# First-layer sender gather: ten tiles moved from GpSimd indirect DMAs to row-by-row Sync DMAs

A Trainium2 kernel in raw Bass, reviewed for correctness before it was run.

## The reference

~~~python
import numpy as np
import jax
import jax.numpy as jnp
def _softmax(x, axis=-1):
    return jax.nn.softmax(x, axis=axis)
def _gelu(x):
    return jax.nn.gelu(x, approximate=True)
def _silu(x):
    return jax.nn.silu(x)
def _sigmoid(x):
    return jax.nn.sigmoid(x)
def _layernorm(x, axis=-1, eps=1e-05):
    m = jnp.mean(x, axis=axis, keepdims=True)
    v = jnp.var(x, axis=axis, keepdims=True)
    return (x - m) / jnp.sqrt(v + eps)
def _scatter_add(tgt, idx, src, axis=0):
    return tgt.at[idx].add(src)
def _segment_sum(src, seg, n):
    return jax.ops.segment_sum(src, seg, n)
kernel_name = 'mk_gnn_preln_d2_gnn_r8_42a9e3'
def setup_inputs(seed: int=0):
    np.random.seed(seed)
    _w = jnp.asarray
    def _rec_inputs():
        import jax
        import jax.numpy as jnp
        _gk = jax.random.key(seed)
        x = -0.000202 + 1 * jax.random.normal(jax.random.fold_in(_gk, 1), (6250, 128), jnp.float32)
        _s = jax.random.randint(jax.random.fold_in(_gk, 2), (50000,), 0, 6250, jnp.int32)
        _d = jax.random.randint(jax.random.fold_in(_gk, 3), (50000,), 0, 6250, jnp.int32)
        _loop = jnp.arange(6250, dtype=jnp.int32)
        src = jnp.concatenate([_s, _d, _loop])
        dst = jnp.concatenate([_d, _s, _loop])
        _o = jnp.argsort(dst, stable=True)
        src = src[_o]
        dst = dst[_o]
        edge_attr_64 = 0.000102155 + 1.00015 * jax.random.normal(jax.random.fold_in(_gk, 12), (106250, 64), jnp.float32)
        edge_weight = jax.random.uniform(jax.random.fold_in(_gk, 14), (106250,), jnp.float32, 0.0, 0.999999)
        return (x, src, dst, edge_attr_64, edge_weight)
    x, src, dst, edge_attr_64, edge_weight = _rec_inputs()
    def _L0_gnn_setup():
        import jax, jax.numpy as jnp
        import numpy as np
        N, E, F_IN, H, C = (6250, 100000, 128, 4, 32)
        NEG_SLOPE = 0.2
        key = jax.random.key(seed)
        k1, k2, k3, k4, k5, k6, k7 = jax.random.split(key, 7)
        nodes = jax.random.normal(k1, (N, F_IN), dtype=jnp.float32)
        senders = jax.random.randint(k2, (E,), 0, N, dtype=jnp.int32)
        receivers = jax.random.randint(k3, (E,), 0, N, dtype=jnp.int32)
        W = jax.random.normal(k4, (F_IN, H * C), dtype=jnp.float32) / np.sqrt(F_IN)
        b_lin = jnp.zeros((H * C,), dtype=jnp.float32)
        alpha = jax.random.normal(k5, (1, H, 2 * C), dtype=jnp.float32)
        bias = jnp.zeros((H * C,), dtype=jnp.float32)
        return {'nodes': nodes, 'senders': senders, 'receivers': receivers, 'W': W, 'b_lin': b_lin, 'alpha': alpha, 'bias': bias}
    _L0_gnn_all = _L0_gnn_setup()
    _L0_gnn_in = {k: v for k, v in _L0_gnn_all.items() if k in ('W', 'b_lin', 'alpha', 'bias')}
    del _L0_gnn_all
    def _L1_gnn_setup():
        import jax, jax.numpy as jnp
        import numpy as np
        N_NODES = 12500
        N_EDGES = 62500
        IN_CH = 128
        EDGE_CH = 64
        def _glorot(key, shape):
            fan_in, fan_out = (shape[0], shape[1])
            lim = (6.0 / (fan_in + fan_out)) ** 0.5
            return jax.random.uniform(key, shape, jnp.float32, -lim, lim)
        key = jax.random.key(seed)
        ks = jax.random.split(key, 14)
        x = jax.random.normal(ks[0], (N_NODES, IN_CH), jnp.float32)
        edge_index = jax.random.randint(ks[1], (2, N_EDGES), 0, N_NODES, jnp.int64)
        edge_attr = jax.random.normal(ks[2], (N_EDGES, EDGE_CH), jnp.float32)
        timestamps = jax.random.uniform(ks[3], (N_EDGES,), jnp.float32)
        We1 = _glorot(ks[4], (EDGE_CH, 2 * EDGE_CH))
        be1 = jnp.zeros((2 * EDGE_CH,), jnp.float32)
        We2 = _glorot(ks[5], (2 * EDGE_CH, IN_CH))
        be2 = jnp.zeros((IN_CH,), jnp.float32)
        Wt = _glorot(ks[6], (1, IN_CH))
        bt = jnp.zeros((IN_CH,), jnp.float32)
        Wn1 = _glorot(ks[7], (2 * IN_CH, IN_CH))
        bn1 = jnp.zeros((IN_CH,), jnp.float32)
        Wn2 = _glorot(ks[8], (IN_CH, IN_CH))
        bn2 = jnp.zeros((IN_CH,), jnp.float32)
        return {'x': x, 'edge_index': edge_index, 'edge_attr': edge_attr, 'timestamps': timestamps, 'We1': We1, 'be1': be1, 'We2': We2, 'be2': be2, 'Wt': Wt, 'bt': bt, 'Wn1': Wn1, 'bn1': bn1, 'Wn2': Wn2, 'bn2': bn2}
    _L1_gnn_all = _L1_gnn_setup()
    _L1_gnn_in = {k: v for k, v in _L1_gnn_all.items() if k in ('We1', 'be1', 'We2', 'be2', 'Wt', 'bt', 'Wn1', 'bn1', 'Wn2', 'bn2')}
    del _L1_gnn_all
    return {'x': x, 'src': src, 'dst': dst, 'edge_attr_64': edge_attr_64, 'edge_weight': edge_weight, 'L0_gnn_W': _L0_gnn_in['W'], 'L0_gnn_b_lin': _L0_gnn_in['b_lin'], 'L0_gnn_alpha': _L0_gnn_in['alpha'], 'L0_gnn_bias': _L0_gnn_in['bias'], 'L1_gnn_We1': _L1_gnn_in['We1'], 'L1_gnn_be1': _L1_gnn_in['be1'], 'L1_gnn_We2': _L1_gnn_in['We2'], 'L1_gnn_be2': _L1_gnn_in['be2'], 'L1_gnn_Wt': _L1_gnn_in['Wt'], 'L1_gnn_bt': _L1_gnn_in['bt'], 'L1_gnn_Wn1': _L1_gnn_in['Wn1'], 'L1_gnn_bn1': _L1_gnn_in['bn1'], 'L1_gnn_Wn2': _L1_gnn_in['Wn2'], 'L1_gnn_bn2': _L1_gnn_in['bn2']}
def reference(x, src, dst, edge_attr_64, edge_weight, L0_gnn_W, L0_gnn_b_lin, L0_gnn_alpha, L0_gnn_bias, L1_gnn_We1, L1_gnn_be1, L1_gnn_We2, L1_gnn_be2, L1_gnn_Wt, L1_gnn_bt, L1_gnn_Wn1, L1_gnn_bn1, L1_gnn_Wn2, L1_gnn_bn2):
    import jax
    import jax.numpy as jnp
    def _L0_gnn_ref(nodes, senders, receivers, W, b_lin, alpha, bias):
        import jax, jax.numpy as jnp
        import numpy as np
        N, E, F_IN, H, C = (6250, 100000, 128, 4, 32)
        NEG_SLOPE = 0.2
        n = nodes.shape[0]
        x = nodes @ W + b_lin
        loop = jnp.arange(n, dtype=senders.dtype)
        snd = jnp.concatenate([senders, loop])
        rcv = jnp.concatenate([receivers, loop])
        sent = x[snd]
        recvd = x[rcv]
        feat = jnp.concatenate([sent, recvd], axis=1).reshape(-1, H, 2 * C)
        logits = jnp.sum(feat * alpha, axis=-1)
        logits = jax.nn.leaky_relu(logits, negative_slope=NEG_SLOPE)
        seg_max = jax.ops.segment_max(logits, rcv, num_segments=n)
        e = jnp.exp(logits - seg_max[rcv])
        denom = jax.ops.segment_sum(e, rcv, num_segments=n)
        att = e / denom[rcv]
        msgs = att[:, :, None] * sent.reshape(-1, H, C)
        out = jax.ops.segment_sum(msgs, rcv, num_segments=n)
        out = out.reshape(-1, H * C)
        out = out + bias
        return out
    def _L1_gnn_ref(x, edge_index, edge_attr, timestamps, We1, be1, We2, be2, Wt, bt, Wn1, bn1, Wn2, bn2):
        import jax, jax.numpy as jnp
        import numpy as np
        N_NODES = 12500
        N_EDGES = 62500
        IN_CH = 128
        EDGE_CH = 64
        def _glorot(key, shape):
            fan_in, fan_out = (shape[0], shape[1])
            lim = (6.0 / (fan_in + fan_out)) ** 0.5
            return jax.random.uniform(key, shape, jnp.float32, -lim, lim)
        ts = timestamps[:, None]
        ef = jax.nn.relu(edge_attr @ We1 + be1) @ We2 + be2
        tw = jax.nn.sigmoid(ts @ Wt + bt)
        ef = ef * tw
        row, col = (edge_index[0], edge_index[1])
        combined = jnp.concatenate([x[row], ef], axis=1)
        msg = jax.nn.relu(combined @ Wn1 + bn1) @ Wn2 + bn2
        out = jax.ops.segment_sum(msg, col, num_segments=x.shape[0])
        return out + x
    edge_index = jnp.stack([src, dst])
    h = jnp.maximum(_layernorm(x, axis=-1), 0.0)
    x = x + _L0_gnn_ref(h, src, dst, L0_gnn_W, L0_gnn_b_lin, L0_gnn_alpha, L0_gnn_bias)
    h = jnp.maximum(_layernorm(x, axis=-1), 0.0)
    x = x + _L1_gnn_ref(h, edge_index, edge_attr_64, edge_weight, L1_gnn_We1, L1_gnn_be1, L1_gnn_We2, L1_gnn_be2, L1_gnn_Wt, L1_gnn_bt, L1_gnn_Wn1, L1_gnn_bn1, L1_gnn_Wn2, L1_gnn_bn2)
    return x
_drawn_inputs = setup_inputs
def setup_inputs(seed=0):
    import zlib
    import numpy as np
    out = dict(_drawn_inputs(seed))
    spreads = {'L0_gnn_b_lin': (0.0, 0.1),
     'L0_gnn_bias': (0.0, 0.1),
     'L1_gnn_be1': (0.0, 0.32),
     'L1_gnn_be2': (0.0, 0.1),
     'L1_gnn_bt': (0.0, 0.64),
     'L1_gnn_bn1': (0.0, 0.1),
     'L1_gnn_bn2': (0.0, 0.1)}
    factors = {'edge_weight': 8.0, 'L1_gnn_Wt': 6.954}
    for name, (base, spread) in spreads.items():
        noise = np.random.default_rng([zlib.crc32(name.encode()), seed]).standard_normal(out[name].shape)
        drawn = base * np.exp(spread * noise) if base else spread * noise
        out[name] = jnp.asarray(drawn.astype(out[name].dtype))
    for name, factor in factors.items():
        out[name] = (out[name] * factor).astype(out[name].dtype)
    return out
~~~

## The kernel before

This version passed the check below.

Parts that the change does not touch are left out, as marked.

~~~python
from contextlib import ExitStack
import concourse.bass as bass
from concourse import mybir
from concourse.alu_op_type import AluOpType as ALU
P = 128
N = 6250
E = 106250
CH = 128
EC = 64
HEADS = 4
HC = CH // HEADS
SH = 2
NB = (N + P - 1) // P
NPAD = NB * P
CB = 7
CHUNKS = NB // CB
UB = 4
UNITS = -(-NB // UB)
EARLY = 3
TG = 4
GE = TG * P
RG = 8
HALF = RG // 2
GROUPS = -(-E // (GE * RG)) * RG
TILES = GROUPS * TG
ROUNDS = GROUPS // RG
EPAD = TILES * P
RT = RG * TG
ACCW = (N + P + P - 1) // P * P
BIG = 1.0e38
EPS = 1e-5
LCOL = 5
RW = CH + SH
Q4 = P // TG
RING = 3 * RG
SPAN_SIZES = [HALF] + [RG] * (ROUNDS - 1) + [HALF]
SPANS = [(sum(SPAN_SIZES[:r]), z) for r, z in enumerate(SPAN_SIZES)]
TURNS = len(SPANS)
assert sum(SPAN_SIZES) == GROUPS and all(z % HALF == 0 for z in SPAN_SIZES)
def gnn_layers(nc, a, out, table1, table2):
    fp32, bf16, i32 = mybir.dt.float32, mybir.dt.bfloat16, mybir.dt.int32
    ACT = mybir.ActivationFunctionType
    AX = mybir.AxisListType
    ds = bass.ds
    ctx = ExitStack()
    with ctx:
        ctx.enter_context(nc.allow_non_contiguous_dma(reason="columns of 128 numbers"))
        def sb(name, shape, dt=fp32, st=ctx):
            return st.enter_context(nc.sbuf_tensor(name, shape, dt))
        def sem(name):
            return ctx.enter_context(nc.semaphore(name))
        pair = [ctx.enter_context(nc.psum_tensor(f"pair{n}", [P, 2, 512], fp32)) for n in range(2)]
        upper = [ctx.enter_context(nc.psum_tensor(f"bank{n}", [P, 512], fp32)) for n in range(4, 8)]
        bank = [pair[n // 2][:, n % 2, :] for n in range(4)] + [b[:, :] for b in upper]
        both_sums = [pair[n][:, :, :] for n in range(2)]
        row_sums = [bank[0], bank[2]]
        stat_sums = [bank[1], bank[3]]
        x_rows = sb("x_rows", [P, NB, CH])
        feat = sb("feat", [P, NB, RW])
        logit = sb("logit", [P, NB, HEADS])
# ... lines 61 to 76 left out
        gathered = [sem(f"gathered{k}") for k in range(RG)]
        def first_nodes(dve, regs, i, h):
            dve.load(regs, dst_first[0:1, ds(i * RT + h * HALF * TG, HALF * TG)])
            return [dve.snap(r, min_val=0, max_val=N) for r in regs]
# ... lines 81 to 83 left out
        with ExitStack() as st:
# ... lines 85 to 110 left out
            with nc.Block() as block:
                @block.sync
                def _(sp):
# ... lines 114 to 124 left out
                    sp.dma_start(dst_first[:, :], a["dst_first"]).then_inc(first_in, 16)
                    sp.dma_start(index[:, :], a["src_tile"]).then_inc(idx_in, 16)
                    sp.dma_start(dst_int[:, :], a["dst_tile"]).then_inc(dst_in, 16)
                    sp.dma_start(first_all[:, :], a["dst_first"].rearrange("o t -> (o t)").partition_broadcast(P)).then_inc(dst_in, 16)
# ... lines 129 to 136 left out
                @block.gpsimd
                def _(gp):
                    gp.iota(iota_int[:, :], pattern=[[1, P]], base=0, channel_multiplier=0).then_inc(iota_done, 1)
                    gp.iota(iota_cint[:, :], pattern=[[1, 1]], base=0, channel_multiplier=1).then_inc(iota_done, 1)
                    gp.memset(ident[:, :], 0.0).then_inc(sel_done, 1)
                    gp.wait_ge(sel_done, 1)
                    gp.affine_select(out=ident[:, :], in_=ident[:, :], compare_op=ALU.not_equal, fill=1.0, base=0,
                                     pattern=[[-1, P]], channel_multiplier=1).then_inc(sel_done, 1)
                    gp.memset(eps_col[:, :], EPS).then_inc(sel_done, 1)
                    gp.memset(alpha_bd[:, :], 0.0).then_inc(const_set, 1)
                    for c in range(CHUNKS):
                        blk = slice(c * CB, (c + 1) * CB)
                        gp.wait_ge(mean_done, c + 1)
                        if c >= 3:
                            gp.wait_ge(relu_done, CB * (c - 2))
                        gp.tensor_tensor(centred[:, c % 3], x_rows[:, blk, :], nmean[:, blk].unsqueeze(2).broadcast_to([P, CB, CH]),
                                         ALU.add).then_inc(centred_done, 1)
                    gp.memset(acc[:, :], 0.0).then_inc(zero_done, 1)
                    gp.memset(acc_w[:, :], 0.0).then_inc(zero_done, 1)
                    gp.wait_ge(zero_done, 2)
                @block.scalar
                def _(act):
# ... lines 159 to 174 left out
                    act.wait_ge(w_t, 1)
                    act.copy(w0_t[:, :], bank[0][:, 0:P]).then_inc(w_tc, 1)
                    act.wait_ge(wa_done, 1)
                    act.copy(w0_ext[:, 0:CH], w0[:, :]).then_inc(wa_copied, 1)
                    act.copy(w0_ext[:, CH:CH + HEADS], bank[1][:, 0:HEADS]).then_inc(wa_copied, 1)
                    act.copy(bias_ext[:, CH:CH + HEADS], bank[1][:, 8:8 + HEADS]).then_inc(ba_ready, 1)
                    def normalize(c):
                        act.wait_ge(norm_done, c + 1)
# ... lines 183 to 187 left out
                    def keep(c):
                        act.wait_ge(turned, c + 1)
                        if c >= 2:
                            act.wait_ge(projected, c - 1)
                        act.copy(feats_t[:, c % 2, 0:4 * P], bank[2][:, :]).then_inc(copied, 1)
                        act.copy(feats_t[:, c % 2, 4 * P:], bank[3][:, 0:3 * P]).then_inc(copied, 1)
                    for s in range(CHUNKS + 1):
                        if s + 1 < CHUNKS:
# ... lines 196 to 202 left out
                def _(dve):
# ... lines 204 to 211 left out
                    def mean(c):
                        blk = slice(c * CB, (c + 1) * CB)
                        dve.wait_ge(x_in[c], 16)
                        link(dve.tensor_reduce(sums[:, blk], x_rows[:, blk, :], AX.X, ALU.add))
                        dve.tensor_scalar(nmean[:, blk], sums[:, blk], -1.0 / CH, None, ALU.mult).then_inc(mean_done, 1)
                    def scale(c):
                        blk = slice(c * CB, (c + 1) * CB)
# ... lines 219 to 255 left out
                def _(pe):
# ... lines 257 to 260 left out
                    pe.matmul(bank[1][:, 0:HEADS], w0_t[:, :], alpha_bd[:, :], start=True, stop=True)
                    pe.matmul(bank[1][:, 8:8 + HEADS], blin_rep[:, :], alpha_bd[:, :], start=True, stop=True).then_inc(wa_done, 1)
                    def turn(c):
                        pe.wait_ge(relu_done, CB * (c + 1))
                        if c >= 1:
                            pe.wait_ge(copied, 2 * c)
                        for b in range(CB):
                            last = pe.transpose(bank[2 + b // 4][:, b % 4 * P:(b % 4 + 1) * P], normed[:, c % 2, b, :], ident[:, :])
                        last.then_inc(turned, 1)
                    def project(c):
                        if c == 0:
                            pe.wait_ge(wa_copied, 2)
                        pe.wait_ge(copied, 2 * (c + 1))
                        if c >= 1:
                            pe.wait_ge(small_sync, 3 * c)
                            pe.wait_ge(rows_done, 4 * c)
                        for b in range(CB):
                            o = b % 3 * (CH + HEADS)
                            last = pe.matmul(bank[4 + b // 3][:, o:o + CH + HEADS], feats_t[:, c % 2, b * P:(b + 1) * P],
                                             w0_ext[:, :], start=True, stop=True)
                        last.then_inc(projected, 1)
                    for s in range(CHUNKS + 1):
                        if s < CHUNKS:
                            turn(s)
                        if s >= 1:
                            project(s - 1)
        with ExitStack() as st:
            rows0 = sb("rows0", [P, RING, TG, RW], st=st)
            bias_all = sb("bias_all", [P, CH], st=st)
            dn = sb("dn", [SH * (RT + 2) - 2, 2, P + 2], i32, st)
            line = sb("line", [SH * (RT + 2) - 2, P + 2], st=st)
            wide = [SH * (RT + 2) - 2, P]
            ends = sb("ends", wide, st=st)
            pen_f = sb("pen_f", wide, st=st)
            pen_b = sb("pen_b", wide, st=st)
            head_pen = sb("head_pen", wide, st=st)
            tail_pen = sb("tail_pen", wide, st=st)
            row_pen = sb("row_pen", [SH * (RT + 2) - 2, 2], st=st)
            same = sb("same", [1, 1], st=st)
            fore = sb("fore", wide, st=st)
            seg_max = sb("seg_max", wide, st=st)
            with_prev = sb("with_prev", wide, st=st)
            top0 = sb("top0", wide, st=st)
            shifted = sb("shifted", wide, st=st)
            weights = sb("weights", [SH * (RT + 2) - 2, 2, P], st=st)
            delta = sb("delta", [1, 2, SH], st=st)
            select = sb("select", [1, SH, P], st=st)
            select_w = sb("select_w", [1, SH, P], st=st)
            factor = sb("factor", [P, 1], st=st)
            factor_w = sb("factor_w", [P, 1], st=st)
            edge_w = sb("edge_w", [P, 2, RT, LCOL], st=st)
            sizes = sorted({z for _, z in SPANS})
            pens = {z: sb(f"pens{z}", [1, 2, SH * (z * TG + 2)], st=st) for z in sizes}
            edge_of = {z: sb(f"edge_of{z}", [1, 2, SH * (z * TG + 2)], st=st) for z in sizes}
            runs = {z: sb(f"runs{z}", [1, 2, SH * (z * TG + 2)], st=st) for z in sizes}
            lg_cols = {z: sb(f"lg_cols{z}", [P, SH * (z * TG + 2)], st=st) for z in sizes}
            bias_in, biased, dn_used, set_done, sc = (
                sem(n) for n in ("bias_in", "biased", "dn_used", "set_done", "sc"))
            dn_in = [sem(f"dn_in{q}") for q in range(2)]
            (pen_ready, pen_turned, lg_kept, lg_turned, seg_ready, ends_turned, rows_ready, carry_turned, delta_ready, spread, shift_ready,
             top_ready, w_ready, w_turned, ew_ready, factor_done) = (
                sem(n) for n in ("pen_ready", "pen_turned", "lg_kept", "lg_turned", "seg_ready", "ends_turned", "rows_ready", "carry_turned",
                                 "delta_ready", "spread", "shift_ready", "top_ready", "w_ready", "w_turned", "ew_ready", "factor_done"))
            oh0, scaled0, agg0, acc0 = (sem(n) for n in ("oh0", "scaled0", "agg0", "acc0"))
            half_in = [sem(f"half_in{s}") for s in range(RING // HALF)]
            def tiles(r):
                return SPANS[r][1] * TG
            def pitch(r):
                return tiles(r) + 2
            def lines(r):
                return SH * pitch(r) - 2
            def groups(r):
                return range(SPANS[r][0], SPANS[r][0] + SPANS[r][1])
            def ring_parts(r):
                g, z = SPANS[r]
                fit = min(z, RING - g % RING)
                return [(g, fit), (g + fit, z - fit)][:1 if fit == z else 2]
            def data_cols(v, r):
                return v.rearrange("o w (h n) -> o w h n", h=SH)[:, :, :, 1:tiles(r) + 1]
            def turned_cols(base, r):
                return bank[6][0:1, base:base + 2 * SH * pitch(r)].rearrange("o (w h n) -> o w h n", w=2, h=SH)[:, :, :, 0:tiles(r)]
            with nc.Block() as block:
                @block.sync
                def _(sp):
                    sp.dma_start(bias_all[:, :], a["bias"].partition_broadcast(P)).then_inc(bias_in, 16)
                    at = 0
                    for r in range(TURNS):
                        if r >= 2:
                            sp.wait_ge(dn_used, r - 1)
                        sp.dma_start(dn[0:lines(r), r % 2, :], a["dst_halo"][at:at + lines(r), :]).then_inc(dn_in[r % 2], 16)
                        at += SH * pitch(r)
                @block.gpsimd
                def _(gp):
                    for g in range(GROUPS):
                        if g >= RING:
                            gp.wait_ge(agg0, g - RING + 1)
                        for t in range(TG):
                            n = g * TG + t
                            gp.indirect_dma_start(rows0[:, g % RING, t, :], None, table1,
                                                  bass.IndirectOffsetOnAxis(index[:, n:n + 1], 0)).then_inc(half_in[g % RING // HALF], 16)
                @block.vector
                def _(dve):
                    regs = [dve.alloc_register(f"first0_{q}") for q in range(HALF * TG)]
                    dve.memset(stat_sums[0][:, :], 0.0).then_inc(set_done, 1)
                    dve.memset(stat_sums[1][:, :], 0.0).then_inc(set_done, 1)
                    dve.memset(select[:, :, :], 0.0).then_inc(set_done, 1)
                    dve.memset(select_w[:, :, :], 0.0).then_inc(set_done, 1)
                    dve.memset(edge_w[:, :, :, SH:SH + 1], 1.0).then_inc(set_done, 1)
                    for z in sizes:
                        dve.memset(pens[z][:, :, :], -BIG).then_inc(set_done, 1)
                        dve.memset(edge_of[z][:, :, :], -BIG).then_inc(set_done, 1)
                        dve.memset(lg_cols[z][:, :], 0.0).then_inc(set_done, 1)
                    dve.wait_ge(set_done, 5 + 3 * len(sizes))
                    for h in range(SH):
                        dve.memset(select[:, h, h * HC:(h + 1) * HC], 1.0).then_inc(set_done, 1)
                        dve.memset(select_w[:, h, h::Q4], 1.0).then_inc(set_done, 1)
                    dve.wait_ge(dst_in, 16 * 2)
                    dve.tensor_tensor(dst_rel[:, :], dst_int[:, :], first_all[:, :], ALU.subtract).then_inc(rel_done, 1)
                    dve.wait_ge(bias_in, 16)
                    dve.tensor_tensor(x_rows[:, :, :], x_rows[:, :, :], bias_all[:, :].unsqueeze(1).broadcast_to([P, NB, CH]),
                                      ALU.add).then_inc(biased, 1)
                    dve.wait_ge(set_done, 5 + 2 * SH + 3 * len(sizes))
                    dve.wait_ge(rel_done, 1)
                    done = [0]
# ... lines 385 to 389 left out
                    def penalties(r):
                        n = lines(r)
                        dve.wait_ge(dn_in[r % 2], 16 * (r // 2 + 1))
                        dve.tensor_copy(line[0:n, :], dn[0:n, r % 2, :]).then_inc(dn_used, 1)
                        dve.wait_ge(dn_used, r + 1)
                        here = line[0:n, 1:P + 1]
# ... lines 396 to 398 left out
                        settle()
                        dve.tensor_scalar(row_pen[0:n, :], row_pen[0:n, :], -BIG, None, ALU.mult).then_inc(pen_ready, 1)
                        note(dve.tensor_scalar(pen_f[0:n, :], pen_f[0:n, :], -BIG, None, ALU.mult))
                        note(dve.tensor_scalar(pen_b[0:n, :], ends[0:n, :], -BIG, None, ALU.mult))
# ... lines 403 to 415 left out
                    def scan_row_ends(r):
# ... lines 417 to 424 left out
                        settle()
                        dve.tensor_scalar(delta[:, 1, :], delta[:, 0, :], 0.0, same[:, :], ALU.min, ALU.mult).then_inc(delta_ready, 1)
                        if r + 1 < TURNS:
                            note(dve.tensor_copy(edge_of[SPANS[r + 1][1]][:, 0, 0::pitch(r + 1)], runs[z][:, 0, tiles(r)::step]))
# ... lines 429 to 437 left out
                    def first_of(g):
                        dve.load(regs, dst_first[0:1, g * TG:(g + HALF) * TG])
                        return [dve.snap(v, min_val=0, max_val=N) for v in regs]
                    def rescale(r, at):
                        dve.wait_ge(factor_done, 2 * (r + 1))
                        note(dve.tensor_scalar(acc[:, ds(at[0], 1)], acc[:, ds(at[0], 1)], factor[:, 0:1], None, ALU.mult))
                        note(dve.tensor_scalar(acc_w[:, ds(at[0], 1)], acc_w[:, ds(at[0], 1)], factor_w[:, 0:1], None, ALU.mult))
                        settle()
                    def mask(n):
                        dve.tensor_scalar(onehot[:, n // TG % 2, n % TG, :], iota_row[:, :], dst_rel[:, n:n + 1], None, ALU.is_equal).then_inc(oh0, 1)
                    def add(n, v):
                        if n:
                            dve.wait_ge(acc0, n)
                        dve.tensor_tensor(acc2[:, :, ds(v, P)], acc2[:, :, ds(v, P)], both_sums[n // TG % 2][:, :, n % TG * P:(n % TG + 1) * P],
                                          ALU.add).then_inc(acc0, 1)
                    def sum_group(g, at):
                        dve.wait_ge(agg0, g + 1)
                        for t in range(TG):
                            if g + 2 < GROUPS:
# ... lines 457 to 493 left out
                def _(pe):
                    pe.wait_ge(set_done, 5 + 2 * SH + 3 * len(sizes))
                    def turn_penalties(r):
                        n, step = lines(r), SH * pitch(r)
                        pe.wait_ge(pen_ready, r + 1)
                        for way in range(2):
                            last = pe.transpose(bank[6][0:1, way * step:way * step + n], row_pen[0:n, way:way + 1], ident[0:n, 0:n])
                        last.then_inc(pen_turned, 1)
                    def turn_logits(r):
                        n = lines(r)
                        pe.wait_ge(lg_kept, sum(len(ring_parts(q)) for q in range(r + 1)))
                        pe.transpose(bank[4][0:n, 0:P], lg_cols[SPANS[r][1]][:, 0:n], ident[:, :]).then_inc(lg_turned, 1)
                    def turn_row_ends(r):
                        n, step = lines(r), SH * pitch(r)
                        pe.wait_ge(seg_ready, r + 1)
                        for way, col in enumerate((P - 1, 0)):
                            last = pe.transpose(bank[6][0:1, (2 + way) * step:(2 + way) * step + n], seg_max[0:n, col:col + 1], ident[0:n, 0:n])
                        last.then_inc(ends_turned, 1)
                    def turn_carries(r):
                        n = lines(r)
                        pe.wait_ge(rows_ready, 2 * (r + 1))
                        for way in range(2):
                            last = pe.matmul(bank[7][0:n, way:way + 1], runs[SPANS[r][1]][:, way, 2 * way:2 * way + n], ident[0:1, 0:1], start=True, stop=True)
                        last.then_inc(carry_turned, 1)
                    def spread_delta(r):
                        pe.wait_ge(delta_ready, r + 1)
# ... lines 520 to 522 left out
                        for h in range(SH):
                            last = pe.matmul(bank[4][:, P + 1:P + 2], select_w[:, h, :], delta[:, 1, h:h + 1], start=(h == 0), stop=(h == SH - 1))
                        last.then_inc(spread, 1)
                    def turn_weights(r):
                        n, step = lines(r), SH * pitch(r)
                        pe.wait_ge(w_ready, r + 1)
                        pe.transpose(bank[5][:, 0:n], weights[0:n, 0, :], ident[0:n, 0:n])
                        pe.wait_ge(top_ready, r + 1)
                        pe.transpose(bank[5][:, step:step + n], weights[0:n, 1, :], ident[0:n, 0:n]).then_inc(w_turned, 1)
                    def sum_group(r, g):
                        k = g - SPANS[r][0]
                        if k == 0:
                            pe.wait_ge(ew_ready, 2 * (r + 1))
                        pe.wait_ge(oh0, (g + 1) * TG)
                        if g >= 2:
                            pe.wait_ge(acc0, (g - 1) * TG)
                        for t in range(TG):
                            pe.matmul(stat_sums[g % 2][t * Q4:t * Q4 + LCOL, t * P:(t + 1) * P], edge_w[:, r % 2, k * TG + t, :], onehot[:, g % 2, t, :],
                                      start=True, stop=True)
                        pe.wait_ge(scaled0, (g + 1) * TG * SH)
                        for t in range(TG):
                            last = pe.matmul(row_sums[g % 2][:, t * P:(t + 1) * P], rows0[:, g % RING, t, 0:CH], onehot[:, g % 2, t, :], start=True, stop=True)
                        last.then_inc(agg0, 1)
                    turn_penalties(0)
                    turn_logits(0)
                    turn_row_ends(0)
                    turn_carries(0)
                    turn_weights(0)
                    spread_delta(0)
                    for r in range(1, TURNS + 1):
                        span = groups(r - 1)
                        for k, g in enumerate(span):
                            sum_group(r - 1, g)
                            if r == TURNS:
                                continue
                            if k == 0:
                                turn_penalties(r)
                            if g == span[-3]:
                                turn_logits(r)
                            if g == span[-2]:
                                turn_row_ends(r)
                            if g == span[-1]:
                                turn_carries(r)
                        if r < TURNS:
                            turn_weights(r)
                            spread_delta(r)
                @block.scalar
                def _(act):
                    act.wait_ge(set_done, 5 + 2 * SH + 3 * len(sizes))
                    def keep_logits(r):
                        for g in groups(r)[::HALF]:
                            act.wait_ge(half_in[g % RING // HALF], 16 * TG * HALF * (g // RING + 1))
                        for g, z in ring_parts(r):
                            n = (g - SPANS[r][0]) * TG
                            act.copy(lg_cols[SPANS[r][1]][:, :].rearrange("p (h n) -> p h n", h=SH)[:, :, n:n + z * TG],
                                     rows0[:, g % RING:g % RING + z, :, CH:RW].rearrange("p g t h -> p h (g t)")).then_inc(lg_kept, 1)
                    def exponentials(r):
                        n = lines(r)
                        act.wait_ge(shift_ready, r + 1)
                        act.activation(weights[0:n, 0, :], shifted[0:n, :], ACT.Exp).then_inc(w_ready, 1)
                    def keep_weights(r):
                        step = SH * pitch(r)
                        act.wait_ge(w_turned, r + 1)
                        for kind in range(2):
                            act.copy(edge_w[:, r % 2, 0:tiles(r), kind * (SH + 1):kind * (SH + 1) + SH].rearrange("p t h -> p h t"),
                                     bank[5][:, kind * step:(kind + 1) * step].rearrange("p (h n) -> p h n", h=SH)[:, :, 0:tiles(r)]).then_inc(ew_ready, 1)
                    def factors(r):
                        act.wait_ge(spread, r + 1)
                        act.activation(factor[:, :], bank[4][:, P:P + 1], ACT.Exp).then_inc(factor_done, 1)
                        act.activation(factor_w[:, :], bank[4][:, P + 1:P + 2], ACT.Exp).then_inc(factor_done, 1)
                    def scale_group(r, g):
                        for t in range(TG):
                            for h in range(SH):
                                row = rows0[:, g % RING, t, h * HC:(h + 1) * HC]
                                act.activation(row, row, ACT.Copy, scale=edge_w[:, r % 2, (g - SPANS[r][0]) * TG + t, h:h + 1]).then_inc(scaled0, 1)
                    for r in range(TURNS):
                        keep_logits(r)
                        exponentials(r)
                        keep_weights(r)
                        factors(r)
                        act.wait_ge(ew_ready, 2 * (r + 1))
                        for g in groups(r):
                            scale_group(r, g)
        with ExitStack() as st:
            sums_t = sb("sums_t", [P, NB, LCOL + SH], st=st)
            top = sb("top", [P, NB, HEADS], st=st)
            den = sb("den", [P, NB, HEADS], st=st)
            parts = sb("parts", [P, 2, NB, HEADS], st=st)
            bn1_all = sb("bn1_all", [P, CH], st=st)
            wn1a = sb("wn1a", [P, CH], st=st)
            part = sb("part", [P, 2, UB, CH], st=st)
            turned1 = sb("turned1", [P, 2, UB * P], st=st)
            proj = sb("proj", [P, NB, CH], st=st)
            moments = sb("moments", [P, NB, 6], st=st)
            mean_var = sb("mean_var", [P, NB, 2], st=st)
# ... lines 618 to 639 left out
            with nc.Block() as block:
# ... lines 641 to 648 left out
                @block.gpsimd
                def _(gp):
                    def own_term(u):
                        gp.wait_ge(cb_ready, 1 if u < EARLY else 2)
                        gp.tensor_tensor(heads(feat[:, blocks(u), 0:CH]), heads(feat[:, blocks(u), 0:CH]), per_head(own_scale, u),
                                         ALU.mult).then_inc(owned, 1)
                        gp.wait_ge(owned, u + 1)
                        gp.tensor_tensor(x_rows[:, blocks(u), :], x_rows[:, blocks(u), :], feat[:, blocks(u), 0:CH], ALU.add).then_inc(own, 1)
                    def keep_features(u):
                        gp.wait_ge(hrelu1, upto(u + 1))
                        gp.tensor_tensor(x_rows[:, blocks(u), :], x_rows[:, blocks(u), :], feat[:, blocks(u), 0:CH], ALU.add).then_inc(cleared, 1)
                    for u in range(UNITS):
                        own_term(u)
                    for u in range(UNITS - EARLY):
                        keep_features(u)
                    gp.wait_ge(s_t, UNITS)
                    gp.memset(acc[:, :], 0.0).then_inc(cleared, 1)
                    for u in range(UNITS - EARLY, UNITS):
                        keep_features(u)
                    gp.wait_ge(cleared, 1 + UNITS)
                @block.tensor
                def _(pe):
                    def turn_stats(u):
                        if u >= 2:
                            pe.wait_ge(sums_kept, u - 1)
                        for j, b in enumerate(each(u)):
                            last = pe.transpose(bank[6 + u % 2][:, j * P:(j + 1) * P], acc_w[:, b * P:(b + 1) * P], ident[:, :])
                        last.then_inc(sw_t, 1)
                    def turn_sums(u):
                        if u >= 2:
                            pe.wait_ge(parted, u - 1)
                        for j, b in enumerate(each(u)):
                            last = pe.transpose(bank[u % 2][:, j * P:(j + 1) * P], acc[:, b * P:(b + 1) * P], ident[:, :])
                        last.then_inc(s_t, 1)
                    def turn(u):
                        pe.wait_ge(hrelu1, upto(u + 1))
                        if u >= 2:
                            pe.wait_ge(relu1_s, u - 1)
                        for j, b in enumerate(each(u)):
                            last = pe.transpose(bank[2 + u % 2][:, j * P:(j + 1) * P], feat[:, b, 0:CH], ident[:, :])
                        last.then_inc(turned1_s, 1)
                    def project(u):
                        pe.wait_ge(relu1_s, u + 1)
                        if u >= 2:
                            pe.wait_ge(rows1, u - 1)
                        for j, b in enumerate(each(u)):
                            last = pe.matmul(bank[4 + u % 2][:, j * P:(j + 1) * P], turned1[:, u % 2, j * P:(j + 1) * P], wn1a[:, :], start=True, stop=True)
                        last.then_inc(proj1, 1)
                    for u in range(UNITS):
                        turn_stats(u)
# ... lines 699 to 815 left out
        with ExitStack() as st:
# ... lines 817 to 835 left out
            with nc.Block() as block:
# ... lines 837 to 881 left out
                def _(pe):
# ... lines 883 to 901 left out
                    def aggregate(i, k, first):
# ... lines 903 to 906 left out
                        for t in range(TG):
                            last = pe.matmul(bank[6 + k % 2][:, t * P:(t + 1) * P], msg[:, k % 2, t, :], onehot[:, k % 2, t, :], start=True, stop=True)
                        last.then_inc(agg1, 1)
                    skewed(pe, ((0, first_product), (1, second_product), (2, third_product), (3, aggregate)))
                @block.scalar
                def _(act):
# ... lines 913 to 918 left out
                    def time_gate(i, k, first):
                        if k % HALF == 0:
                            act.wait_ge(ts_in[k // HALF], 16 * (i + 1))
                        if not (first and k < 2):
                            act.wait_ge(efd, i * RG + k - 1)
# ... lines 924 to 932 left out
                def _(dve):
# ... lines 934 to 959 left out
                    def add(i, k, first):
# ... lines 961 to 963 left out
                        for t in range(TG):
                            v = at[0][k % HALF * TG + t]
                            if not (first and k == 0 and t == 0):
                                dve.wait_ge(acc1, (i * RG + k) * TG + t)
                            dve.tensor_tensor(acc[:, ds(v, P)], acc[:, ds(v, P)], bank[6 + k % 2][:, t * P:(t + 1) * P], ALU.add).then_inc(acc1, 1)
                    def steps(i, first):
                        for k in range(RG):
# ... lines 971 to 980 left out
                    for k in range(3):
                        for lag, part_of in ((2, masks), (1, gated), (2, add_sender), (3, add)):
                            if k < lag:
                                part_of(ROUNDS - 1, k - lag + RG, False)
                    dve.wait_ge(acc1, TILES)
        f_done, o_done = sem("f_done"), sem("o_done")
        o_out = [sem(f"o_out{c}") for c in range(CHUNKS)]
        with nc.Block() as block:
            @block.tensor
            def _(pe):
                for c in range(CHUNKS):
                    if c >= 2:
                        pe.wait_ge(o_done, 2 * (c - 1))
                    for b in range(CB):
                        last = pe.matmul(bank[c % 2 * 2 + b // 4][:, b % 4 * P:(b % 4 + 1) * P],
                                         acc[:, (c * CB + b) * P:(c * CB + b + 1) * P], wn2[:, :], start=True, stop=True)
                        if b % 4 == 3 or b == CB - 1:
                            last.then_inc(f_done, 1)
            @block.vector
            def _(dve):
                for c in range(CHUNKS):
                    for j, (b0, m) in enumerate(((0, 4), (4, 3))):
                        dve.wait_ge(f_done, 2 * c + j + 1)
                        at = slice(c * CB + b0, c * CB + b0 + m)
                        dve.tensor_tensor(x_rows[:, at, :], bank[c % 2 * 2 + j][:, 0:m * P].rearrange("p (m c) -> p m c", m=m),
                                          x_rows[:, at, :], ALU.add).then_inc(o_done, 1)
            @block.sync
            def _(sp):
# ... lines 1009 to 1017 left out
                for c in range(CHUNKS):
                    sp.wait_ge(o_out[c], 32 if (c + 1) * CB * P > N else 16)
def kernel(**inputs):
    import numpy as np
    import concourse.bacc as bacc
    from concourse.bass_utils import run_bass_kernel_spmd
    def arr(name):
        return np.ascontiguousarray(np.asarray(inputs[name]))
    def padded(v, shape, fill=0):
        full = np.full(shape, fill, v.dtype)
        full[tuple(slice(0, s) for s in v.shape)] = v
        return full
    src = padded(arr("src"), (EPAD,))
    dst = padded(arr("dst"), (EPAD,), N)
    line = np.full((EPAD + 2,), -1, dst.dtype)
    line[1:EPAD + 1] = dst
    halo = np.stack([line[n * P:n * P + P + 2] for n in range(TILES)])
    halo = np.concatenate([padded(halo[g * TG:(g + z) * TG], (z * TG + 2, P + 2)) for g, z in SPANS for _ in range(SH)])
    feed = {
        "x": padded(arr("x"), (NPAD, CH)),
        "src_tile": np.ascontiguousarray(src.reshape(TILES, P).T),
        "dst_tile": np.ascontiguousarray(dst.reshape(TILES, P).T),
        "dst_first": np.ascontiguousarray(dst.reshape(TILES, P)[:, 0]).reshape(1, TILES),
        "dst_halo": np.ascontiguousarray(halo),
        "ea_t": np.ascontiguousarray(padded(arr("edge_attr_64"), (EPAD, EC)).T),
        "ts": padded(arr("edge_weight"), (EPAD,)),
        "W": arr("L0_gnn_W"), "b_lin": arr("L0_gnn_b_lin"), "alpha": arr("L0_gnn_alpha"), "bias": arr("L0_gnn_bias"),
        "We1": arr("L1_gnn_We1"), "be1": arr("L1_gnn_be1"), "We2": arr("L1_gnn_We2"), "be2": arr("L1_gnn_be2"),
        "Wt": arr("L1_gnn_Wt"), "bt": arr("L1_gnn_bt"), "Wn1": arr("L1_gnn_Wn1"), "bn1": arr("L1_gnn_bn1"),
        "Wn2": arr("L1_gnn_Wn2"), "bn2": arr("L1_gnn_bn2"),
    }
    nc = bacc.Bacc("TRN2", target_bir_lowering=False, num_devices=1)
    arrays, aps = {}, {}
    for name, v in feed.items():
        arrays[f"in_{name}"] = v
        aps[name] = nc.dram_tensor(f"in_{name}", v.shape, mybir.dt.from_np(v.dtype), kind="ExternalInput").ap()
    fp32 = mybir.dt.float32
    out = nc.dram_tensor("out_0", (N, CH), fp32, kind="ExternalOutput").ap()
    table1 = nc.dram_tensor("table1", (NPAD, RW), fp32, kind="Internal").ap()
    table2 = nc.dram_tensor("table2", (NPAD, CH), fp32, kind="Internal").ap()
    gnn_layers(nc, aps, out, table1, table2)
    return run_bass_kernel_spmd(nc, [arrays], core_ids=[0]).results[0]["out_0"]
~~~

## The change

The first layer's edge loop fetches one sender row per edge with GpSimd indirect DMAs. The change hands one tile in every twenty groups, from group 24 on, to the Sync queue, which loads sixteen indices into registers at a time and issues one dynamic-row DMA per edge into a three-slot buffer `rows_x`. The `dst_halo` loads are interleaved with these row copies so that they still arrive in time. The logit copies, scaling and matmuls pick the right buffer through `row_of` and `ring_parts`.

~~~diff
--- before.py
+++ after.py
@@ -35,8 +35,11 @@
 RING = 3 * RG
 SPAN_SIZES = [HALF] + [RG] * (ROUNDS - 1) + [HALF]
 SPANS = [(sum(SPAN_SIZES[:r]), z) for r, z in enumerate(SPAN_SIZES)]
 TURNS = len(SPANS)
+LINE_TILES = [g * TG for g in range(24, GROUPS, 20)]
+LINE_SLOTS = 3
+BATCH = 16
 assert sum(SPAN_SIZES) == GROUPS and all(z % HALF == 0 for z in SPAN_SIZES)
 def gnn_layers(nc, a, out, table1, table2):
     fp32, bf16, i32 = mybir.dt.float32, mybir.dt.bfloat16, mybir.dt.int32
     ACT = mybir.ActivationFunctionType
@@ -284,9 +287,11 @@
                             turn(s)
                         if s >= 1:
                             project(s - 1)
         with ExitStack() as st:
-            rows0 = sb("rows0", [P, RING, TG, RW], st=st)
+            rows0 = sb("rows0", [P, RING * TG, RW], st=st)
+            rows_x = sb("rows_x", [P, LINE_SLOTS, RW], st=st)
+            line_index = sb("line_index", [1, len(LINE_TILES) * P], i32, st)
             bias_all = sb("bias_all", [P, CH], st=st)
             dn = sb("dn", [SH * (RT + 2) - 2, 2, P + 2], i32, st)
             line = sb("line", [SH * (RT + 2) - 2, P + 2], st=st)
             wide = [SH * (RT + 2) - 2, P]
@@ -322,43 +327,74 @@
                 sem(n) for n in ("pen_ready", "pen_turned", "lg_kept", "lg_turned", "seg_ready", "ends_turned", "rows_ready", "carry_turned",
                                  "delta_ready", "spread", "shift_ready", "top_ready", "w_ready", "w_turned", "ew_ready", "factor_done"))
             oh0, scaled0, agg0, acc0 = (sem(n) for n in ("oh0", "scaled0", "agg0", "acc0"))
             half_in = [sem(f"half_in{s}") for s in range(RING // HALF)]
+            line_in = [sem(f"line_in{s}") for s in range(LINE_SLOTS)]
+            line_index_in = sem("line_index_in")
             def tiles(r):
                 return SPANS[r][1] * TG
             def pitch(r):
                 return tiles(r) + 2
             def lines(r):
                 return SH * pitch(r) - 2
             def groups(r):
                 return range(SPANS[r][0], SPANS[r][0] + SPANS[r][1])
+            def gathered_until(g):
+                own = [n for n in range((g // HALF + 1) * HALF * TG) if n // TG % RING // HALF == g % RING // HALF and n not in LINE_TILES]
+                return 16 * len(own)
+            def line_total(j):
+                return 16 * P * (j // LINE_SLOTS + 1)
+            def row_of(n):
+                if n in LINE_TILES:
+                    return rows_x[:, LINE_TILES.index(n) % LINE_SLOTS, :]
+                return rows0[:, n % (RING * TG), :]
             def ring_parts(r):
-                g, z = SPANS[r]
-                fit = min(z, RING - g % RING)
-                return [(g, fit), (g + fit, z - fit)][:1 if fit == z else 2]
+                n, end = SPANS[r][0] * TG, (SPANS[r][0] + SPANS[r][1]) * TG
+                cuts = sorted({n, end, *(x for x in range(n, end) if x % (RING * TG) == 0), *(x + d for x in LINE_TILES for d in (0, 1) if n <= x < end)})
+                return list(zip(cuts, cuts[1:]))
             def data_cols(v, r):
                 return v.rearrange("o w (h n) -> o w h n", h=SH)[:, :, :, 1:tiles(r) + 1]
             def turned_cols(base, r):
                 return bank[6][0:1, base:base + 2 * SH * pitch(r)].rearrange("o (w h n) -> o w h n", w=2, h=SH)[:, :, :, 0:tiles(r)]
             with nc.Block() as block:
                 @block.sync
                 def _(sp):
                     sp.dma_start(bias_all[:, :], a["bias"].partition_broadcast(P)).then_inc(bias_in, 16)
-                    at = 0
-                    for r in range(TURNS):
+                    sp.dma_start(line_index[:, :], a["src_lines"]).then_inc(line_index_in, 16)
+                    regs = [sp.alloc_register(f"line{q}") for q in range(BATCH)]
+                    def halo(r):
+                        at = sum(SH * pitch(q) for q in range(r))
                         if r >= 2:
                             sp.wait_ge(dn_used, r - 1)
                         sp.dma_start(dn[0:lines(r), r % 2, :], a["dst_halo"][at:at + lines(r), :]).then_inc(dn_in[r % 2], 16)
-                        at += SH * pitch(r)
+                    def line(j, o):
+                        sp.load(regs, line_index[0:1, j * P + o:j * P + o + BATCH])
+                        for q, v in enumerate(regs):
+                            row = sp.snap(v, min_val=0, max_val=N - 1)
+                            sp.dma_start(rows_x[o + q:o + q + 1, j % LINE_SLOTS, :], table1[ds(row, 1), :]).then_inc(line_in[j % LINE_SLOTS], 16)
+                    halo(0)
+                    halo(1)
+                    sp.wait_ge(line_index_in, 16)
+                    loaded = 2
+                    for j, n in enumerate(LINE_TILES):
+                        if j >= LINE_SLOTS:
+                            sp.wait_ge(agg0, LINE_TILES[j - LINE_SLOTS] // TG + 1)
+                        for o in range(0, P, BATCH):
+                            if loaded < TURNS and (loaded - 1) * RG + HALF <= (n // TG - 24) + o * 20 // P:
+                                halo(loaded)
+                                loaded += 1
+                            line(j, o)
+                    for r in range(loaded, TURNS):
+                        halo(r)
                 @block.gpsimd
                 def _(gp):
                     for g in range(GROUPS):
                         if g >= RING:
                             gp.wait_ge(agg0, g - RING + 1)
-                        for t in range(TG):
-                            n = g * TG + t
-                            gp.indirect_dma_start(rows0[:, g % RING, t, :], None, table1,
-                                                  bass.IndirectOffsetOnAxis(index[:, n:n + 1], 0)).then_inc(half_in[g % RING // HALF], 16)
+                        for n in range(g * TG, (g + 1) * TG):
+                            if n not in LINE_TILES:
+                                gp.indirect_dma_start(rows0[:, n % (RING * TG), :], None, table1,
+                                                      bass.IndirectOffsetOnAxis(index[:, n:n + 1], 0)).then_inc(half_in[g % RING // HALF], 16)
                 @block.vector
                 def _(dve):
                     regs = [dve.alloc_register(f"first0_{q}") for q in range(HALF * TG)]
                     dve.memset(stat_sums[0][:, :], 0.0).then_inc(set_done, 1)
@@ -540,9 +576,9 @@
                             pe.matmul(stat_sums[g % 2][t * Q4:t * Q4 + LCOL, t * P:(t + 1) * P], edge_w[:, r % 2, k * TG + t, :], onehot[:, g % 2, t, :],
                                       start=True, stop=True)
                         pe.wait_ge(scaled0, (g + 1) * TG * SH)
                         for t in range(TG):
-                            last = pe.matmul(row_sums[g % 2][:, t * P:(t + 1) * P], rows0[:, g % RING, t, 0:CH], onehot[:, g % 2, t, :], start=True, stop=True)
+                            last = pe.matmul(row_sums[g % 2][:, t * P:(t + 1) * P], row_of(g * TG + t)[:, 0:CH], onehot[:, g % 2, t, :], start=True, stop=True)
                         last.then_inc(agg0, 1)
                     turn_penalties(0)
                     turn_logits(0)
                     turn_row_ends(0)
@@ -570,13 +606,19 @@
                 def _(act):
                     act.wait_ge(set_done, 5 + 2 * SH + 3 * len(sizes))
                     def keep_logits(r):
                         for g in groups(r)[::HALF]:
-                            act.wait_ge(half_in[g % RING // HALF], 16 * TG * HALF * (g // RING + 1))
-                        for g, z in ring_parts(r):
-                            n = (g - SPANS[r][0]) * TG
-                            act.copy(lg_cols[SPANS[r][1]][:, :].rearrange("p (h n) -> p h n", h=SH)[:, :, n:n + z * TG],
-                                     rows0[:, g % RING:g % RING + z, :, CH:RW].rearrange("p g t h -> p h (g t)")).then_inc(lg_kept, 1)
+                            act.wait_ge(half_in[g % RING // HALF], gathered_until(g))
+                        for n, end in ring_parts(r):
+                            o = n - SPANS[r][0] * TG
+                            into = lg_cols[SPANS[r][1]][:, :].rearrange("p (h n) -> p h n", h=SH)[:, :, o:o + end - n]
+                            if n in LINE_TILES:
+                                j = LINE_TILES.index(n)
+                                act.wait_ge(line_in[j % LINE_SLOTS], line_total(j))
+                                act.copy(into, rows_x[:, j % LINE_SLOTS:j % LINE_SLOTS + 1, CH:RW].rearrange("p t h -> p h t")).then_inc(lg_kept, 1)
+                            else:
+                                s = n % (RING * TG)
+                                act.copy(into, rows0[:, s:s + end - n, CH:RW].rearrange("p t h -> p h t")).then_inc(lg_kept, 1)
                     def exponentials(r):
                         n = lines(r)
                         act.wait_ge(shift_ready, r + 1)
                         act.activation(weights[0:n, 0, :], shifted[0:n, :], ACT.Exp).then_inc(w_ready, 1)
@@ -592,9 +634,9 @@
                         act.activation(factor_w[:, :], bank[4][:, P + 1:P + 2], ACT.Exp).then_inc(factor_done, 1)
                     def scale_group(r, g):
                         for t in range(TG):
                             for h in range(SH):
-                                row = rows0[:, g % RING, t, h * HC:(h + 1) * HC]
+                                row = row_of(g * TG + t)[:, h * HC:(h + 1) * HC]
                                 act.activation(row, row, ACT.Copy, scale=edge_w[:, r % 2, (g - SPANS[r][0]) * TG + t, h:h + 1]).then_inc(scaled0, 1)
                     for r in range(TURNS):
                         keep_logits(r)
                         exponentials(r)
@@ -1036,8 +1078,9 @@
     feed = {
         "x": padded(arr("x"), (NPAD, CH)),
         "src_tile": np.ascontiguousarray(src.reshape(TILES, P).T),
         "dst_tile": np.ascontiguousarray(dst.reshape(TILES, P).T),
+        "src_lines": np.ascontiguousarray(src.reshape(TILES, P)[LINE_TILES]).reshape(1, -1),
         "dst_first": np.ascontiguousarray(dst.reshape(TILES, P)[:, 0]).reshape(1, TILES),
         "dst_halo": np.ascontiguousarray(halo),
         "ea_t": np.ascontiguousarray(padded(arr("edge_attr_64"), (EPAD, EC)).T),
         "ts": padded(arr("edge_weight"), (EPAD,)),
~~~

## The check

The check is the build for the chip, then a run in the instruction-level simulator with its race detector on. The run must end, and the outputs must be finite and agree with the reference within bounds. The ways it can end:

A. it passes
B. a data race: two accesses to the same memory (SBUF, PSUM or DRAM) that nothing orders, a PSUM bank conflict among them
C. a semaphore race: a wait that different increments can meet, or an increment or clear that is not ordered with a wait and can change what the wait sees
D. deadlock or hang: instructions wait on each other for ever, whether the build finds the cycle, the simulator stops, or the run times out
E. NaN or inf turns up in an output or on the way
F. wrong values: finite, but they differ from the reference by more than the check allows
G. a read of memory that was never written or still holds another tile's data, or an access out of bounds
H. the build refuses the kernel: no space, an operand or instruction that the hardware rules do not allow, or a check of the builder such as low-precision accumulation
I. the chip stops the program with an error

## The review, before the run

The constants are GROUPS = 208, TILES = 832 and TURNS = 27. `LINE_TILES` holds ten tiles at groups 24, 44, …, 204, each the first tile of its group and of its half.

**Deadlock on Sync (first suspicion).** One queue now carries both halos and lines, so a halo wait can hold back lines and the reverse.
- `(loaded - 1) * RG + HALF` is the first group of span `loaded`. Within line j the threshold runs over 20j + {0,2,5,7,10,12,15,17}.
- This places halo(2) at j=0, o=80. Halos 3, 4 and 5 fall in j=1, halos 6 and 7 in j=2, and halo(8) at j=3, o=0. Halo(25) falls at j=9, o=112, and halo(26) follows the loop.
- Before line j, Sync waits for `agg0` ≥ 20j−35. Halo(r) in that trip has a span start of at least 20j. PE needs `pen_ready` for r just after the first group of span r−1, at about 20j−8 or later. The slack is over 25 groups.
- Halo(r) waits only for `penalties(r-2)`, about three spans back, where every line tile involved has already been issued. No cycle was found. The hidden DVE order could shift this by a span without closing one.

**`rows_x` slots.**
- Sync writes them. ACT copies the logits and scales in place, and PE reads.
- Reuse is gated by `sp.wait_ge(agg0, LINE_TILES[j - LINE_SLOTS] // TG + 1)`, which is the completion of that group's last matmul. ACT's accesses precede it through `scaled0`.
- PE sees the DMA data because ACT waited on `line_in` before scaling.

**`line_in` counts.**
- Each tile has 8 batches × 16 DMAs × 16 = 2048 increments. `line_total(j)` is 2048·(j//3+1), with a maximum of 8192.
- Tile j+3 cannot increment until ACT has passed tile j's wait, through `scaled0` and `agg0`, so no wait can be met by foreign increments.

**`half_in` counts.**
- `gathered_until` counts exactly the tiles GpSimd issues for that half slot up to that trip. Halves with a line tile add 15×16 instead of 16×16.
- GpSimd's gate, `agg0` ≥ g−23, still follows ACT's previous wait.

**`ring_parts` and `lg_kept`.**
- Cuts fall at span ends, at multiples of 96, and at x and x+1 for each line tile. Span 3 gives (80,96), (96,97), (97,112).
- No `rows0` copy wraps or covers a skipped slot, so no stale or unwritten tile is read. A line part is always one tile wide.
- PE sums the same `len(ring_parts(q))`, and each part makes one increment.

**Indices and shapes.**
- `src_lines` is int32 [1, 1280], in the same tile order as `src_tile`.
- Rows are bounded by N−1 = 6249, and `table1` has 6272 rows.
- Destination and source are both [1,130]. Both logit-copy sides are [P,2,m].
- `n % (RING*TG)` equals the old `(g % RING, t)` slot.

**Names and registers.**
- The local `def line` in the Sync function does not disturb the `line` tensor that DVE uses.
- Sixteen registers, reloaded and passed through `snap` before use, match the existing DVE pattern. `line_index` is waited for before the first load.

**Ordering with neighbouring phases.** GpSimd already reads `table1` at the start of this block without a local wait, so the block boundary orders the table writes for Sync too. All ten line tiles are awaited by ACT before the block ends, so no DMA outlives the buffer.

**Space.**
- `rows_x` adds 1560 bytes per partition. `line_index` adds 5120, since a one-partition tensor reserves its bytes on every partition.
- The visible tensors plus likely hidden globals come to about 195–202 KB, against roughly 208 KiB usable on the Trainium skill's SBUF page. Four semaphores are added.

**Numerics.** The same values enter the same matmuls in the same order.

The least trusted place is the builder's side of the Sync path: SBUF room, 1280 register-addressed DMAs, and a semaphore reaching 8192. No visible rule refuses any of them.

Chances: A 86%, B 2%, C 2%, D 3%, E 0.5%, F 1%, G 1%, H 4%, I 0.5%.

Forecast: A.

## The result

The version passed the check. It also gave the right result on a Trainium2 chip.

## Which parts matter

Each of these was run through the same check:

- the change without its part at lines 351 to 360 (from `at += SH * pitch(r)`) of the kernel before: was refused by the build ("IndexError: too many indices for AP: access pattern is 3-dimensional, but 4 were indexed /   line 1083, in kernel: gnn_layers(nc, aps, out, table1, table2) /   line 370, in gnn_layers: @block.gpsimd")
- the change without its part at lines 544 to 578 (from `last = pe.matmul(row_sums[g % 2][:, t * P:(t + 1) * P], rows0[:, g % R`) of the kernel before: was refused by the build ("IndexError: too many indices for AP: access pattern is 3-dimensional, but 4 were indexed /   line 1095, in kernel: gnn_layers(nc, aps, out, table1, table2) /   line 529, in gnn_layers: @block.tensor")

## Why

**It passed.** The build accepted the kernel, the simulator ran it to the end with no race reported, and the chip gave the right result. The orderings below come from the code. The slips named are "not run" unless a run is cited.

**One Sync queue for halos and line rows.** Halo(r) starts a span at group 8(r−1)+4. `if loaded < TURNS and (loaded - 1) * RG + HALF <= ...` issues it once the loop's count, 20j plus 0 to 17, reaches that start. Counted out, every halo issued in line j's trip has a start of at least 20j.
- Before line j (j ≥ 3), Sync waits for `agg0` ≥ 20j−35.
- PE first needs halo(r), through `pen_ready`, after the first group of span r−1, at 20j−8 or later. So PE's own waits let it meet the Sync wait without any halo queued behind it; PE also needs DVE, whose order is partly in omitted lines.
- Slip: all later halos moved behind the line loop. In code order Sync would first reach the wait before line 3, for `agg0` ≥ 25, with halo(2) queued after it. PE would stop in `turn_penalties(2)` after group 4 at the latest, with `agg0` at most 5. Sync would wait for PE, PE for DVE's `pen_ready`, and DVE for halo(2), for ever.

**`half_in` totals.** The half holding groups 24 to 27 has 15 gathers, because tile 96 left GpSimd. After two trips `half_in[0]` stands at 256 + 240 = 496, and `gathered_until(24)` returns 496.
- Slip: the old formula, which asks for 512. ACT would stop in `keep_logits` of the span of groups 20 to 27. The next increments of that semaphore come from GpSimd at group 48, behind `agg0` ≥ 25, which needs ACT to scale group 24 after that same `keep_logits`. Neither could move.

**`line_in` totals.** A tile adds 128 × 16 = 2048, and `line_total` asks for every increment issued on that slot so far. Tile j+3 is issued only after tile j's group is finished, so later increments cannot fill an earlier wait.

**Reuse of `rows_x`.** Sync writes, ACT copies logits and scales in place, and PE reads. PE waits on `scaled0` before its matmul and raises `agg0` on the group's last one. `sp.wait_ge(agg0, LINE_TILES[j - LINE_SLOTS] // TG + 1)` therefore follows the last reader. Without such an order, the new rows would race with ACT and PE.

**Cuts in `ring_parts`.** Span 3 splits into (80,96), (96,97) and (97,112), so no `rows0` copy covers the slot that GpSimd skipped. Without the cuts at 256 and 257, span 8 would be one `rows0` copy: slot 64 would supply tile 160's logits, and ACT would never wait on `line_in` for tile 256's rows before scaling them. PE's count uses the same function, `sum(len(ring_parts(q)) for q in range(r + 1))`, so `lg_kept` keeps step.

**Same row for the same edge.** `src.reshape(TILES, P)[LINE_TILES]` puts partition p of line j at `j * P + p`. That is the index `src_tile` holds for that tile and partition.

**The runs with a part left out.** Both were refused by the build: "IndexError: too many indices for AP: access pattern is 3-dimensional, but 4 were indexed". They show that `rows0`'s new three-dimensional shape binds the GpSimd and PE users to the change. They say nothing about waits, slots or halo order.

**Not settled.** The DVE step order and the table writes lie partly in omitted lines, so the exact slack for `dn_used` is not shown. Speed is not shown either.

## On a chip

By the Trainium skill's DMA page an HWDGE DMA runs on k ≤ 16 engines, with k dividing the slowest non-size-1 dimension, and the sequencer posts the other 16 − k increments without waiting for data. Each line DMA moves a [1,130] row and 16 does not divide 130, so some of its increments come before the data lands. A wait below the full total would not show that the data had landed; `line_total` is the full total, and the next tile on the slot cannot add to it before that wait is met. The reported chip run gave the right result; whether completion timing could differ on other runs is not shown.

## The review in hindsight

The forecast was right. The deciding step was to treat the shared Sync queue as the main risk and count it: halo(2) at j=0, o=80, the wait of 20j−35, and PE's need at about 20j−8. The counts for `line_in` (2048 per tile, 8192 at most) and for the short halves (15×16) were also worked out and hold.

Two steps were softer. For `dn_used` the review says "every line tile involved has already been issued" without a count. One is possible in outline: line j−1 lies in group 20j+4, and penalties(r−2), three spans back as the review assumed, falls near group 20j−24 for the earliest halo of the trip. The exact DVE step is in omitted lines. The SBUF figure of "about 195–202 KB" rested on a guess about hidden tensors; the successful build settled that the tensors fit, not the figure.

The review also named the builder's side of the Sync path as least trusted. That path was accepted. The part-removed runs point instead at the indexing of `rows0`, which the review covered when it matched `n % (RING*TG)` to the old slot.

## What to carry to other kernels

When one producer's work is split between two queues, recount every semaphore total that assumed a full set. Derive the copy cuts and the consumer's count from one function, as `ring_parts` does here. When two streams share one in-order queue, compare for each wait the latest progress it needs with the earliest point at which work queued behind it is required. When a buffer loses a dimension, change every user together: both runs that left users on the old indexing were refused by the build.
